# A change to a kernel

A Trainium2 kernel in raw Bass for eight cores. Each change is traced through the code before it is run; then its result is given, and at the end why.

## The inputs

From the reference program:

~~~python
kernel_name = 'mk_xattn_seq_d2_seqx_r8_d480f5'
~~~

The reference program's inputs, by name, type and shape, before any split over the cores:

~~~text
x: float32 [8, 256, 128]
ctx_1024: float32 [8, 256, 128]
fside_1x16xSxS2_0: float32 [1, 16, 256, 256]
mask_BxSxS2_bk1: bool [8, 256, 256]
mask_BxSxS2_bk0: bool [8, 256, 256]
L0_xattn_attn_2d_bias: float32 [1, 16, 256, 256]
L0_xattn_sa_wq: float32 [128, 128]
L0_xattn_sa_bq: float32 [128]
L0_xattn_sa_wk: float32 [128, 128]
L0_xattn_sa_bk: float32 [128]
L0_xattn_sa_wv: float32 [128, 128]
L0_xattn_sa_bv: float32 [128]
L0_xattn_sa_wo: float32 [128, 128]
L0_xattn_sa_bo: float32 [128]
L0_xattn_sa_g: float32 [128]
L0_xattn_sa_b: float32 [128]
L0_xattn_ca_wq: float32 [128, 128]
L0_xattn_ca_bq: float32 [128]
L0_xattn_ca_wk: float32 [128, 128]
L0_xattn_ca_bk: float32 [128]
L0_xattn_ca_wv: float32 [128, 128]
L0_xattn_ca_bv: float32 [128]
L0_xattn_ca_wo: float32 [128, 128]
L0_xattn_ca_bo: float32 [128]
L0_xattn_ca_g: float32 [128]
L0_xattn_ca_b: float32 [128]
L0_xattn_ff_w1: float32 [128, 512]
L0_xattn_ff_b1: float32 [512]
L0_xattn_ff_w2: float32 [512, 128]
L0_xattn_ff_b2: float32 [128]
L0_xattn_ff_g: float32 [128]
L0_xattn_ff_b: float32 [128]
L1_xattn_qn_w: float32 [128]
L1_xattn_qn_b: float32 [128]
L1_xattn_cn_w: float32 [128]
L1_xattn_cn_b: float32 [128]
L1_xattn_n2_w: float32 [128]
L1_xattn_n2_b: float32 [128]
L1_xattn_q_w: float32 [128, 128]
L1_xattn_kv_w: float32 [128, 256]
L1_xattn_proj_w: float32 [128, 128]
L1_xattn_proj_b: float32 [128]
L1_xattn_fc1_w: float32 [128, 512]
L1_xattn_fc1_b: float32 [512]
L1_xattn_fc2_w: float32 [512, 128]
L1_xattn_fc2_b: float32 [128]
~~~

## The kernel

This version passes the check below. Parts that the changes do not touch are left out, as marked.

~~~python
import concourse.bass as bass
from concourse import mybir
from contextlib import ExitStack
B, S, D, H, F = 8, 256, 128, 16, 512
P = 128
HD = D // H
KT = S // P
EPS = 1e-5
MASKED = -2.0 ** 100
SCALE = {"A": float(D) ** -0.5, "C": float(D) ** -0.5, "L": float(HD) ** -0.5}
CORES = 8
HALVES = S // P
NB = B * HALVES // CORES
JOBS = [("A", 0), ("C", 0), ("A", 1), ("C", 1), ("L", 0), ("L", 1)]
HG = 4
NG = H // HG
PAIR = 2
UNITS = H // PAIR
HALF_UNITS = UNITS // 2
N_UNITS = UNITS * len(JOBS)
QK = P + S
ALL, QUERIES, KEYS = slice(0, QK), slice(0, P), slice(P, QK)
PARTS = 4
Q_HI, Q_LO, K_HI, K_LO = slice(0, 2), slice(2, 4), slice(0, 4, 2), slice(1, 4, 2)
PACKS = {
# ... lines 26 to 32 left out
    "last": [("Lq", PARTS * D), ("Lo", D), ("fc1", F), ("fc2", F)],
}
UNDER = {"start1": ("last", 0), "start2": ("last", 2 * P)}
NC = F // P
COLUMN = {"Aq": 0, "Ak": 1, "Cq": 2, "Ck": 3, "b1": 4, "fc1_b": 8, "Av": 12, "Cv": 13, "gK": 14, "bK": 15,
          "gQ": 16, "bQ": 17, "gN": 18, "bN": 19, "lo_rows": 20, "q_lo": 21, "k_lo": 22,
          "first_q": 23, "first_k": 27}
VECTORS = ["Ao_b", "gA", "bA", "Co_b", "gC", "bC", "ff_b2", "gF", "bF", "Lo_b", "fc2_b"]
S_BANKS, T_BANKS, STAGE_BANKS = 3, 2, 2
LEAD_S, LEAD_M = 3, 3
N_SHIFTED = 5
N_PROBS = 2
WARM_UPS = 5
PLACES = {
    "tensor": {
        -3: [("first0", "A", 0), ("first1", "A", 0), ("first2", "A", 0)], -1: [("first3", "A", 0)],
        0.25: [("qk", "C", 0), ("v", "A", 0)], 1.25: [("v", "C", 0)], 1.5: [("qk", "A", 1)], 4.25: [("qk", "C", 1)],
        5.5: [("v", "C", 1)], 6.5: [("v", "A", 1)], 11: [("kT", "K", 0), ("fin", "A", 0)], 11.25: [("k", "L", 0)],
        12: [("oT", "A", 0)], 13.5: [("oproj", "A", 0)], 17.25: [("v", "L", 0)], 18.5: [("fin", "C", 0)],
        19.25: [("kT", "K", 1)], 20: [("oT", "C", 0), ("v", "L", 1), ("oproj", "C", 0)], 20.25: [("k", "L", 1)],
        22.25: [("ffT", "F", 0)], 23: [("ff1_1", "F", 0), ("ff1_0", "F", 0)], 24.25: [("ff2", "F", 0)],
        28.5: [("qT", "Q", 0)], 29: [("fin", "A", 1), ("q", "L", 0), ("oT", "A", 1), ("oproj", "A", 1)],
        33.25: [("fin", "C", 1)], 34.5: [("oT", "C", 1)], 35.25: [("oproj", "C", 1)], 37.25: [("ffT", "F", 1)],
        38.25: [("ff1_0", "F", 1), ("ff1_1", "F", 1)], 38.5: [("ff2", "F", 1)],
        40: [("fin", "L", 0), ("oT", "L", 0), ("qT", "Q", 1), ("q", "L", 1)], 42: [("oproj", "L", 0)],
        45.5: [("nT", "N", 0)], 47.5: [("fc1_1", "N", 0)],
        49: [("fc1_0", "N", 0), ("fin", "L", 1), ("oT", "L", 1), ("oproj", "L", 1), ("fc2", "N", 0), ("nT", "N", 1),
             ("fc1_0", "N", 1), ("fc1_1", "N", 1), ("fc2", "N", 1)],
    },
# ... lines 62 to 72 left out
    "vector": {
        -3: [("first0", "A", 0), ("first1", "A", 0), ("identity", "I", 0), ("parts0", "A", 0), ("parts1", "A", 0)],
        -2: [("first2", "A", 0), ("first3", "A", 0)], 0: [("parts2", "A", 0)],
        1: [("parts3", "A", 0), ("qk", "C", 0)], 4: [("qk", "A", 1), ("stats", "K", 0)], 6: [("qk", "C", 1)],
        8: [("norm", "K", 0)], 10: [("fin", "A", 0)], 12: [("k", "L", 0)], 13: [("oproj", "A", 0)],
        17: [("stats", "K", 1)], 18: [("norm", "K", 1)], 19: [("fin", "C", 0)],
        20: [("norm", "A", 0), ("oproj", "C", 0), ("norm", "C", 0)], 22: [("k", "L", 1), ("ff1_1", "F", 0)],
        25: [("ff2", "F", 0)], 26: [("norm", "F", 0), ("stats", "Q", 0), ("norm", "Q", 0)],
        29: [("fin", "A", 1), ("q", "L", 0), ("oproj", "A", 1)], 31: [("norm", "A", 1)], 34: [("fin", "C", 1)],
        36: [("oproj", "C", 1)], 38: [("norm", "C", 1), ("ff1_1", "F", 1), ("ff2", "F", 1), ("norm", "F", 1)],
        40: [("stats", "Q", 1), ("fin", "L", 0), ("norm", "Q", 1), ("q", "L", 1)], 43: [("oproj", "L", 0)],
        44: [("norm", "N", 0)], 48: [("fin", "L", 1)],
        49: [("oproj", "L", 1), ("norm", "N", 1), ("fc2", "N", 0), ("fc2", "N", 1)],
    },
    "gpsimd": {
        3: [("stats", "K", 0)], 11: [("resA", "A", 0)], 16: [("stats", "K", 1), ("resA", "A", 1)],
        18: [("oproj", "A", 0)], 19: [("norm", "A", 0), ("oproj", "C", 0)], 25: [("ff2", "F", 0)],
        26: [("stats", "Q", 0)], 28: [("oproj", "A", 1), ("norm", "F", 0)], 32: [("norm", "A", 1)],
        34: [("oproj", "C", 1)], 40: [("ff2", "F", 1), ("stats", "Q", 1)], 42: [("norm", "F", 1)],
        43: [("oproj", "L", 0)], 46: [("oproj", "L", 1)],
    },
}
KEEP_WARM = {("first2", "A", 0): 6, ("oproj", "C", 1): 1, ("q", "L", 1): 2, ("fc2", "N", 0): 3, ("oT", "L", 0): 5,
             ("v", "C", 1): 2, ("oproj", "L", 1): 4, ("k", "L", 0): 3, ("v", "A", 0): 3, ("oT", "L", 1): 4,
             ("fc1_0", "N", 0): 1}
TRANSFERS = [
    ("pack", "start"), ("pack", "start1"), ("row", "mask_A0"), ("pack", "start2"), ("pack", "values"), ("bias", "A", 0),
    ("bias", "A", 1), ("pack", "cross"), ("bias", "A", 2), ("bias", "A", 3), ("pack", "second"), ("row", "c0"),
    ("stack", "qk", "C", 0), ("bias", "C", 0), ("bias", "C", 1), ("bias", "C", 2), ("bias", "C", 3),
    ("stack", "qk", "A", 1), ("row", "vectors"), ("row", "x0"), ("row", "mask_A1"), ("row", "mask_L0"), ("pack", "late"),
    ("stack", "qk", "C", 1), ("row", "x1"), ("row", "c1"), ("stack", "k", "L", 0),
    ("stack", "k", "L", 1), ("row", "mask_L1"), ("pack", "last"),
]
SHIFTED_BY_SCALAR = [2, 3, 5, 11, 12, 16, 18, 19, 20, 23, 28, 31, 33, 35, 37, 39, 40, 43, 44, 46]
LEAD_A = 2
START = UNITS * JOBS.index(("L", 1))
AT_ONCE = (2 * JOBS.index(("C", 1)) + 1, 2 * JOBS.index(("L", 0)) + 1, 2 * JOBS.index(("L", 1)) + 1)
FIRST_STEP, LAST_STEP = -LEAD_S, N_UNITS + 1
IN_SCORE_BANKS = [("fc1_0", "N", 0), ("fc1_1", "N", 0)]
def agenda(engine, step):
    return PLACES[engine].get(step, [])
def number_stage_banks():
    places = PLACES["tensor"]
    uses = [use for step in sorted(places) for use in places[step] if use not in IN_SCORE_BANKS]
    return {use: (n % STAGE_BANKS, n // STAGE_BANKS) for n, use in enumerate(uses)} \
        | {use: (STAGE_BANKS + n, 0) for n, use in enumerate(IN_SCORE_BANKS)}
USES = number_stage_banks()
def unit_of(u):
    return u // UNITS, u % UNITS // HALF_UNITS, u % HALF_UNITS
def head(m, j, n):
    return (PAIR * m + n) * HG + j
def ahead(step, lead):
    units = range(step, step + lead + 1) if step == START else [step + lead]
    return [u for u in units if 0 <= u < N_UNITS and not step < START <= u]
def two_layers(nc: bass.Bass, t_packs, t_x, t_c, t_mask_a, t_mask_l, t_bias_a, t_bias_c, t_vectors, t_out):
    f32, f32r, bf16, u8 = mybir.dt.float32, mybir.dt.float32r, mybir.dt.bfloat16, mybir.dt.uint8
    ALU, ACT = mybir.AluOpType, mybir.ActivationFunctionType
    with ExitStack() as ctx:
        def sb(name, shape, dt=f32):
            return ctx.enter_context(nc.sbuf_tensor(name, shape, dt))
        def bank(name):
            return ctx.enter_context(nc.psum_tensor(name, [P, 512], f32))
        def sem(name):
            return ctx.enter_context(nc.semaphore(name))
        jobs = [f"{layer}{b}" for layer, b in JOBS]
        batches = range(NB)
        packs = {n: sb(f"pack_{n}", [P, sum(w for _, w in parts)]) for n, parts in PACKS.items() if n not in UNDER}
        packed = {}
        for n, parts in PACKS.items():
            at = 0
            if n in UNDER:
                over, first = UNDER[n]
                packs[n] = packs[over][:, first:first + sum(w for _, w in parts)]
            for part, width in parts:
                packed[part] = packs[n][:, at:at + width]
                at += width
        identity = packed["identity"]
        xT, cT = [packed[f"xT{b}"] for b in batches], [packed[f"cT{b}"] for b in batches]
        x_tok, c_tok = [sb(f"x_tok{b}", [P, D]) for b in batches], [sb(f"c_tok{b}", [P, KT, D]) for b in batches]
        mask8 = {f"{k}{b}": sb(f"mask8_{k}{b}", [P, S], u8) for k in "AL" for b in batches}
        mask = {f"{k}{b}": sb(f"mask_{k}{b}", [P, S], bf16) for k in "AL" for b in batches}
        bias = {"A": sb("bias_a", [P, UNITS, PAIR, S]), "C": sb("bias_c", [P, UNITS, PAIR, S])}
        vectors = sb("vectors", [P, len(VECTORS), D])
        identity16 = sb("identity16", [P, P], bf16)
        ones = sb("ones", [1, P])
        zeros = sb("zeros", [P, 512], bf16)
        warm_up, minus_half = sb("warm_up", [P, 1]), sb("minus_half", [P, KT])
        q_plain = {j: sb(f"q_plain_{j}", [P, P]) for j in jobs[1:] if j[0] in "AC"}
        qk_parts = {j: sb(f"qk_parts_{j}", [P, PARTS, QK], f32r) for j in jobs if j[0] in "AC"}
        for b in batches:
            qk_parts[f"L{b}"] = qk_parts[f"A{b}"]
        first_plain = packs["late"][:, 0:2 * QK].rearrange("p (n c) -> p n c", n=2)
        first_hi = packs["late"][:, 2 * QK:4 * QK].rearrange("p (n c) -> p n c", n=2).bitcast(f32r)
        q_hi = sb("q_hi", [P, NG, P], f32r)
        stacks = {j: sb(f"stacks_{j}", [P, NG, QK], f32r) for j in jobs if j[0] in "AC"}
        for b in batches:
            stacks[f"L{b}"] = stacks[f"A{b}"]
        values = {j: sb(f"values_{j}", [P, KT, H, HD + 1]) for j in jobs}
        neg_max = {j: sb(f"neg_max_{j}", [P, H]) for j in jobs}
        shifted = sb("shifted", [P, N_SHIFTED, PAIR, S])
        probsT = sb("probsT", [P, N_PROBS, HALF_UNITS, PAIR, KT, P])
        headsT = {j: sb(f"headsT_{j}", [P, NG, P]) for j in jobs}
        sums = {j: sb(f"sums_{j}", [P, H]) for j in jobs}
        inverse = {j: sb(f"inverse_{j}", [P, H]) for j in jobs}
        attended = {j: sb(f"attended_{j}", [P, H, HD]) for j in jobs}
        attendedT = {j: sb(f"attendedT_{j}", [P, P]) for j in jobs}
        residual = {j: sb(f"residual_{j}", [P, D]) for j in jobs}
        tiles = {"A": 1, "C": 1, "F": 1, "Q": 1, "K": KT, "N": 1}
        norms = [f"{k}{b}" for k in tiles for b in batches]
        summed = {n: sb(f"summed_{n}", [P, D]) for n in norms if n[0] in "ACFN"}
        stats = {n: sb(f"stats_{n}", [P, tiles[n[0]], 6]) for n in norms}
        mean_var = {n: sb(f"mean_var_{n}", [P, tiles[n[0]], 2]) for n in norms}
        rstd = {n: sb(f"rstd_{n}", [P, tiles[n[0]]]) for n in norms}
        centred = {n: sb(f"centred_{n}", [P, D]) for n in norms if n[0] in "ACF"}
# ... lines 187 to 190 left out
        def vec(name):
            return vectors[:, VECTORS.index(name), :]
        def column(name, n=0):
            return packed["columns"][:, COLUMN[name] + n:COLUMN[name] + n + 1]
# ... lines 195 to 197 left out
        stage_bank = [bank(f"stage_bank{n}") for n in range(STAGE_BANKS)] + score_bank[:len(IN_SCORE_BANKS)]
        scores_ready = sem("scores_ready")
        maxima_ready = sem("maxima_ready")
        shifted_ready = sem("shifted_ready")
        shifted_ready_act = sem("shifted_ready_act")
        turned = sem("turned")
        exps_ready = sem("exps_ready")
        heads_ready = sem("heads_ready")
        heads_copied = sem("heads_copied")
        stage_filled = [sem(f"stage_filled{n}") for n in range(len(stage_bank))]
        stage_read = [sem(f"stage_read{n}") for n in range(len(stage_bank))]
        first_hi_ready = sem("first_hi_ready")
        first_stacks = sem("first_stacks")
        hi_ready = {j: sem(f"hi_ready_{j}") for j in jobs}
        stacks_in = {j: [sem(f"stacks_in_{j}{g}") for g in range(NG)] for j in jobs}
        vector_steps = sem("vector_steps")
        variance_ready = {n: sem(f"variance_ready_{n}") for n in norms}
        rstd_ready = {n: sem(f"rstd_ready_{n}") for n in norms}
        centred_ready = {n: sem(f"centred_ready_{n}") for n in norms if n[0] in "ACF"}
        normed_ready = {n: sem(f"normed_ready_{n}") for n in norms}
        residual_ready = {j: sem(f"residual_ready_{j}") for j in jobs}
        base_ready = [sem(f"base_ready{b}") for b in batches]
        mask_ready = {n: sem(f"mask_ready_{n}") for n in mask}
        const_steps = sem("const_steps")
        query_bias = sem("query_bias")
        pads_ready = sem("pads_ready")
        load = {n: sem(f"load_{n}") for n in [*PACKS, "vectors"]}
        load |= {f"{n}{b}": sem(f"load_{n}{b}") for n in ("x", "c", "mask_A", "mask_L") for b in batches}
        bias_in = {k: [sem(f"bias_in_{k}{n}") for n in range(NG)] for k in "AC"}
        stored = sem("stored")
        def stage_taken(eng, use):
            at, before = USES[use]
            eng.wait_ge(stage_read[at], before + 1)
        def stage_full(eng, use):
            at, before = USES[use]
            eng.wait_ge(stage_filled[at], before + 1)
            return stage_bank[at], stage_read[at]
        def stage_free(eng, use):
            at, before = USES[use]
            if before:
                eng.wait_ge(stage_read[at], before)
            return stage_bank[at], stage_filled[at]
        def source_of(layer, b):
            return {"A": (xT[b], xT[b]), "C": (xT[b], cT[b])}[layer] if layer != "L" \
                else (normedT[f"Q{b}"][:], normedT[f"K{b}"][:])
        def hidden_tiles(stage):
            first = int(stage[-1]) * NC // 2
            return range(first, first + NC // 2)
        def weighed_at(u):
            half, at = divmod(u - HALF_UNITS, HALF_UNITS)
            if half < 0 or half >= 2 * len(JOBS):
                return None
            if half in AT_ONCE:
                return (half, range(PAIR * KT)) if at == 0 else None
            return (half, (2 * at, 2 * at + 1)) if at < 2 else None
        def shifted_heads(u):
            by_scalar = sum(v <= u for v in SHIFTED_BY_SCALAR)
            return PAIR * (u + 1) - by_scalar, by_scalar
        def run(step):
            for u in range(FIRST_STEP, LAST_STEP + 1):
                step(u)
        block = ctx.enter_context(nc.Block())
        @block.sync
        def _(sp):
            def get(to, source, name):
                sp.dma_start(to, source).then_inc(load[name], 16)
            def pack(name):
                if name in ("late", "last"):
                    sp.wait_ge(first_stacks, NG)
                get(packs[name][:, :], t_packs[name], name)
            def load_rows(name):
                to, source = {
                    "x": (lambda b: (x_tok[b][:], t_x[b])),
                    "c": (lambda b: (c_tok[b][:], t_c[b].rearrange("(t p) d -> p t d", p=P))),
                    "mask_A": (lambda b: (mask8[f"A{b}"][:], t_mask_a[b])),
                    "mask_L": (lambda b: (mask8[f"L{b}"][:], t_mask_l[b])),
                    "vector": (lambda b: (vectors[:], t_vectors.rearrange("(a n) d -> a n d", a=1)
                                          .broadcast_to([P, len(VECTORS), D]))),
                }[name[:-1]](0 if name == "vectors" else int(name[-1]))
                get(to, source, name)
            def stack(*use):
                stage_taken(sp, use)
                cols = KEYS if use[0] == "k" else ALL
                job = f"{use[1]}{use[2]}"
                if use[1] == "L":
                    sp.wait_ge(scores_ready, UNITS * (JOBS.index(("A", use[2])) + 1))
                for g in range(NG):
                    rows = slice(g * HG * HD, (g + 1) * HG * HD)
                    sp.dma_start(stacks[job][:, g, cols].bitcast(f32), qk_parts[job][rows, :, cols].bitcast(f32))\
                        .then_inc(stacks_in[job][g], 16)
            def load_bias(k, n):
                source = {"A": t_bias_a, "C": t_bias_c}[k]
                units = slice(2 * n, 2 * n + 2)
                sp.dma_start(bias[k][:, units, :, :], source[:, units, :, :]).then_inc(bias_in[k][n], 16)
            moves = {"pack": pack, "bias": load_bias, "stack": stack, "row": load_rows}
            for what, *of in TRANSFERS:
                moves[what](*of)
            for b in batches:
                stage_taken(sp, ("fc2", "N", b))
                sp.dma_start(t_out[b], base[b][:]).then_inc(stored, 16)
            sp.wait_ge(stored, NB * 16)
        @block.tensor
        def _(pe):
            def scores(u):
                i, m, j = unit_of(u)
                (layer, b), job = JOBS[i], jobs[i]
                out = score_bank[u % S_BANKS]
                if j == 0:
                    if layer == "L" and m == 0:
                        stage_taken(pe, ("q", layer, b))
                    for n in range(PAIR):
                        if i == 0:
                            pe.wait_ge(first_stacks, PAIR * m + n + 1)
                            continue
                        pe.wait_ge(stacks_in[job][PAIR * m + n], 16)
                if u >= S_BANKS:
                    pe.wait_ge(maxima_ready, PAIR * (u - S_BANKS + 1))
                if layer == "A":
                    if m == j == 0:
                        pe.wait_ge(const_steps, 4)
                        pe.wait_ge(mask_ready[job], 1)
                    pe.matmul(out[:], identity16[:], mask[job][:].unsqueeze(1).broadcast_to([P, PAIR, S]),
                              start=True, stop=False, skip_group_check=True)
                rows = slice(32 * j, 32 * j + 32)
                for n in range(PAIR):
                    g = PAIR * m + n
                    last = pe.matmul(out[:, n * S:(n + 1) * S], stacks[job][rows, g, 0:P], stacks[job][rows, g, P:QK],
                                     start=layer != "A", stop=True, skip_group_check=True)
                last.then_inc(scores_ready, 1)
            def turn(u):
                out = turn_bank[u % T_BANKS]
                by_pool, by_scalar = shifted_heads(u)
                pe.wait_ge(shifted_ready, by_pool)
                if u in SHIFTED_BY_SCALAR:
                    pe.wait_ge(shifted_ready_act, by_scalar)
                if u >= T_BANKS:
                    pe.wait_ge(exps_ready, u - T_BANKS + 1)
                for n in range(PAIR):
                    for kt in range(KT):
                        at = (n * KT + kt) * P
                        last = pe.transpose(out[:, at:at + P], shifted[:, u % N_SHIFTED, n, kt * P:(kt + 1) * P],
                                            identity)
                last.then_inc(turned, 1)
            def weigh_values(half, parts):
                i, m = divmod(half, 2)
                job = jobs[i]
                if 0 in parts:
                    pe.wait_ge(exps_ready, HALF_UNITS * (half + 1))
                    if half >= 2:
                        pe.wait_ge(heads_copied, half - 1)
                    if m == 0:
                        if i == 0:
                            pe.wait_ge(pads_ready, len(jobs) + 2)
                        stage_taken(pe, ("v", *JOBS[i]))
                for part in parts:
# ... lines 353 to 376 left out
            def project_first(out, g):
                for cols, which in ((QUERIES, "q"), (KEYS, "k")):
                    last = pe.matmul(out[:, cols], packed[f"{which}{g}"], xT[0][:, 0:cols.stop - cols.start],
                                     start=True, stop=True)
                return last
            def transposes(out, sources):
                for n, source in enumerate(sources):
                    last = pe.transpose(out[:, n * P:(n + 1) * P], source, identity)
                return last
            def dense(use):
# ... lines 387 to 396 left out
                if stage.startswith("first"):
                    pe.wait_ge(load["start"], 16)
                    if stage != "first0":
                        pe.wait_ge(load["start1" if stage == "first1" else "start2"], 16)
                elif stage in ("qk", "v") and k in "AC":
                    pe.wait_ge(load["start" if b == 0 else "second"], 16)
                    if k == "C":
                        pe.wait_ge(load["cross"], 16)
# ... lines 405 to 409 left out
                elif stage == "fin":
                    pe.wait_ge(heads_copied, 2 * JOBS.index((k, b)) + 2)
                elif stage in ("kT", "qT", "nT", "ffT"):
                    norm = f"C{b}" if stage == "ffT" else name
                    pe.wait_ge(normed_ready[norm], 1)
                else:
# ... lines 416 to 418 left out
                    for use_before in before[stage]:
                        stage_taken(pe, use_before)
                    pe.wait_ge(load["last" if k in "LN" else "late"], 16)
                if stage in ("qk", "q", "k", "v"):
                    last = project(out, use)
# ... lines 424 to 466 left out
        def _(dve):
            steps = [0]
            def noted(instruction):
                instruction.then_inc(vector_steps, 1)
                steps[0] += 1
            def settled():
                dve.wait_ge(vector_steps, steps[0])
            def maximum(u):
                i, m, j = unit_of(u)
                (layer, b), job = JOBS[i], jobs[i]
                if layer in "AC" and b == 0 and j % 2 == 0:
                    dve.wait_ge(bias_in[layer][u % UNITS // 2], 16)
                if layer == "L" and m == j == 0:
                    dve.wait_ge(mask_ready[job], 1)
                if u >= N_SHIFTED:
                    dve.wait_ge(turned, u - N_SHIFTED + 1)
                dve.wait_ge(scores_ready, u + 1)
                for n in range(PAIR):
                    h = head(m, j, n)
                    dve.tensor_tensor_reduce(
                        out=shifted[:, u % N_SHIFTED, n, :], in0=score_bank[u % S_BANKS][:, n * S:(n + 1) * S],
                        in1=mask[job][:] if layer == "L" else bias[layer][:, u % UNITS, n, :],
                        scale=-1.0, scalar=3.0e38, op0=ALU.add, op1=ALU.min,
                        accum_out=neg_max[job][:, h:h + 1]).then_inc(maxima_ready, 1)
            def rows_of(name):
                k, b = name[0], int(name[1:])
                if k == "K":
                    return lambda t: c_tok[b][:, t, :]
                return lambda t: normed[f"F{b}"][:, 0, :] if k == "Q" else summed[name][:]
# ... lines 496 to 508 left out
            def normalise(name):
                k = name[0]
                dve.wait_ge(rstd_ready[name], 1)
                if k in "ACF":
                    dve.wait_ge(centred_ready[name], 1)
                    last = dve.scalar_tensor_tensor(out=normed[name][:, 0, :], in0=centred[name][:], scalar=rstd[name][:],
                                                    in1=vec("b" + k), op0=ALU.mult, op1=ALU.add)
                else:
                    for t in range(tiles[k]):
                        last = dve.tensor_scalar(normed[name][:, t, :], rows_of(name)(t), mean_var[name][:, t, 0:1],
                                                 rstd[name][:, t:t + 1], ALU.subtract, ALU.mult)
                last.then_inc(normed_ready[name], 1)
            def dense(use):
                stage, k, b = use
                name = f"{k}{b}"
                if stage in ("qk", "k"):
# ... lines 525 to 527 left out
                    if stage == "qk":
                        dve.wait_ge(hi_ready[name], 1)
                        dve.tensor_tensor(parts[:, Q_LO, QUERIES],
                                          q_plain[name][:].unsqueeze(1).broadcast_to([P, 2, P]),
                                          parts[:, Q_HI, QUERIES].bitcast(f32), op=ALU.subtract)
                    dve.wait_ge(hi_ready[name], 2 if stage == "qk" else 1)
                    keys = source[:, KEYS].unsqueeze(1).broadcast_to([P, 2, S])
                    to, hi = parts[:, K_LO, KEYS], parts[:, K_HI, KEYS].bitcast(f32)
# ... lines 536 to 541 left out
                elif stage.startswith("first"):
                    g = int(stage[-1])
                    source, read = stage_full(dve, use)
                    if g == 0:
                        dve.wait_ge(query_bias, 1)
                    plain = first_plain[:, g % 2, :]
                    dve.tensor_scalar(plain[:, QUERIES], source[:, QUERIES], SCALE[k], column("first_q", g), ALU.mult,
                                      ALU.add)
                    dve.tensor_scalar(plain[:, KEYS], source[:, KEYS], column("first_k", g), None, ALU.add)\
                        .then_inc(read, 1)
                elif stage == "identity":
                    dve.wait_ge(load["values"], 16)
                    dve.tensor_copy(identity16[:], identity).then_inc(const_steps, 1)
                elif stage.startswith("parts"):
                    g = int(stage[-1])
                    stage_taken(dve, (f"first{g}", k, b))
                    dve.wait_ge(first_hi_ready, g + 1)
                    dve.tensor_tensor(stacks[name][:, g, :], first_plain[:, g % 2, :],
                                      first_hi[:, g % 2, :].bitcast(f32), op=ALU.subtract).then_inc(first_stacks, 1)
                elif stage == "q":
                    at, _ = USES[use]
                    dve.wait_ge(hi_ready[name], 2)
                    dve.wait_ge(scores_ready, UNITS * (JOBS.index(("A", b)) + 1))
                    dve.scalar_tensor_tensor(out=stacks[name][:, :, QUERIES],
                                             in0=stage_bank[at][:].rearrange("p (g q) -> p g q", g=NG),
                                             scalar=SCALE[k], in1=q_hi[:].bitcast(f32), op0=ALU.mult,
                                             op1=ALU.subtract).then_inc(stage_read[at], 1)
                elif stage == "fin":
                    source, read = stage_full(dve, use)
                    rows = source[:].rearrange("p (h c) -> p h c", h=H)
                    weighed = rows[:, :, HD]
                    if k == "A":
                        noted(dve.scalar_tensor_tensor(out=sums[name][:], in0=neg_max[name][:], scalar=-MASKED / 2,
                                                       in1=weighed, op0=ALU.is_lt, op1=ALU.mult))
                        settled()
                        weighed = sums[name][:]
                    noted(dve.reciprocal(inverse[name][:], weighed))
                    settled()
                    dve.tensor_tensor(attended[name][:], rows[:, :, 0:HD],
                                      inverse[name][:].unsqueeze(2).broadcast_to([P, H, HD]), op=ALU.mult)\
                        .then_inc(read, 1)
                elif stage == "oproj":
                    source, read = stage_full(dve, use)
                    dve.wait_ge(residual_ready[name], 1)
                    norm = f"N{b}" if k == "L" else name
                    total = dve.tensor_tensor(summed[norm][:], source[:, 0:D], residual[name][:], op=ALU.add)
                    total.then_inc(read, 1)
                    stage_taken(dve, use)
                    if k == "A" and b == 0:
                        dve.wait_ge(load["vectors"], 16)
                    statistics(norm)
# ... lines 593 to 598 left out
                elif stage == "ff2":
                    source, read = stage_full(dve, use)
                    dve.wait_ge(normed_ready[f"C{b}"], 1)
                    dve.scalar_tensor_tensor(out=summed[name][:], in0=source[:, 0:D], scalar=0.0,
                                             in1=normed[f"C{b}"][:, 0, :], op0=ALU.max, op1=ALU.add).then_inc(read, 1)
                    stage_taken(dve, use)
                    statistics(name)
                elif stage == "stats":
                    if k == "Q":
                        dve.wait_ge(normed_ready[f"F{b}"], 1)
                    else:
                        dve.wait_ge(load[f"c{b}"], 16)
                    statistics(name)
                elif stage == "norm":
                    normalise(name)
                elif stage == "fc2":
                    source, read = stage_full(dve, use)
                    dve.wait_ge(base_ready[b], 1)
                    dve.tensor_tensor(base[b][:], source[:, 0:D], base[b][:], op=ALU.add).then_inc(read, 1)
            def step(u):
                for use in agenda("vector", u):
                    dense(use)
                for v in ahead(u, LEAD_M):
                    maximum(v)
            dve.memset(zeros[:], 0.0).then_inc(const_steps, 1)
            dve.memset(ones[:], 1.0).then_inc(const_steps, 1)
            dve.memset(head_bank[:], 0.0).then_inc(const_steps, 1)
            dve.wait_ge(load["start"], 16)
            for name, count in (("first_q", NG), ("Aq", 1), ("Cq", 1)):
                at = packed["columns"][:, COLUMN[name]:COLUMN[name] + count]
                dve.tensor_scalar(at, at, SCALE["A"], None, ALU.mult).then_inc(query_bias, 1)
            run(step)
        @block.scalar
        def _(act):
            def exponentials(u):
                half, j = divmod(u, HALF_UNITS)
                act.wait_ge(turned, u + 1)
                if j == 0 and half >= N_PROBS:
                    act.wait_ge(heads_ready, half - N_PROBS + 1)
                act.activation(probsT[:, half % N_PROBS, j, :, :, :].rearrange("p n t q -> p (n t q)"),
                               turn_bank[u % T_BANKS][:], ACT.Exp).then_inc(exps_ready, 1)
            def shift(u):
                i, m, j = unit_of(u)
                h = head(m, j, 1)
                at = shifted[:, u % N_SHIFTED, 1, :]
                act.wait_ge(maxima_ready, PAIR * (u + 1))
                act.activation(at, at, ACT.Identity, bias=neg_max[jobs[i]][:, h:h + 1], scale=-1.0)\
                    .then_inc(shifted_ready_act, 1)
            def copy_heads(half):
                i, m = divmod(half, 2)
                groups = slice(PAIR * m, PAIR * (m + 1))
                act.wait_ge(heads_ready, half + 1)
                act.activation(headsT[jobs[i]][:, groups, :].rearrange("p g q -> p (g q)"),
                               head_bank[:, PAIR * m * P:PAIR * (m + 1) * P], ACT.Copy).then_inc(heads_copied, 1)
            def dense(use):
                stage, k, b = use
                name = f"{k}{b}"
                if stage in ("qk", "k"):
                    source, _ = stage_full(act, use)
                    if k == "L" and b:
                        for g in range(NG):
                            act.wait_ge(stacks_in[f"A{b}"][g], 16)
                    keys = source[:, KEYS].unsqueeze(1).broadcast_to([P, 2, S])
                    to = qk_parts[name][:, K_HI, KEYS]
                    if k == "L":
                        act.activation(to, keys, ACT.Copy).then_inc(hi_ready[name], 1)
                    else:
                        act.wait_ge(query_bias, 3)
                        queries = source[:, QUERIES]
                        act.activation(q_plain[name][:], queries, ACT.Identity, bias=column(k + "q"), scale=SCALE[k])
                        act.activation(qk_parts[name][:, Q_HI, QUERIES], queries.unsqueeze(1).broadcast_to([P, 2, P]),
                                       ACT.Identity, bias=column(k + "q"), scale=SCALE[k]).then_inc(hi_ready[name], 1)
                        act.activation(to, keys, ACT.Identity, bias=column(k + "k")).then_inc(hi_ready[name], 1)
                elif stage.startswith("parts"):
                    g = int(stage[-1])
                    stage_taken(act, (f"first{g}", k, b))
                    if g >= 2:
                        act.wait_ge(first_stacks, g - 1)
# ... lines 677 to 715 left out
            def step(u):
# ... lines 717 to 723 left out
                if u >= 0:
# ... lines 725 to 728 left out
                    for use in agenda("scalar", u + 0.5):
                        dense(use)
                    if weighed_at(u) and PAIR * KT - 1 in weighed_at(u)[1] and u != START:
                        copy_heads(weighed_at(u)[0])
            act.wait_ge(pads_ready, 1)
            act.activation(warm_up[:], warm_up[:], ACT.Exp)
            act.wait_ge(load["start"], 16)
            run(step)
        @block.gpsimd
        def _(pool):
            def shift(u):
                i, m, j = unit_of(u)
                for n in range(1 if u in SHIFTED_BY_SCALAR else PAIR):
                    h = head(m, j, n)
                    at = shifted[:, u % N_SHIFTED, n, :]
                    pool.wait_ge(maxima_ready, PAIR * u + n + 1)
                    pool.tensor_scalar(at, at, -1.0, neg_max[jobs[i]][:, h:h + 1], ALU.mult, ALU.add)\
                        .then_inc(shifted_ready, 1)
            def inverse_root(name):
                pool.wait_ge(variance_ready[name], 1)
                pool.tensor_tensor(rstd[name][:], mean_var[name][:, :, 1], minus_half[:, 0:tiles[name[0]]], op=ALU.pow)\
                    .then_inc(rstd_ready[name], 1)
            def dense(use):
                stage, k, b = use
                name = f"{k}{b}"
                if stage == "oproj":
                    inverse_root(f"N{b}" if k == "L" else name)
                    if k == "L":
                        pool.tensor_tensor(base[b][:], summed[f"N{b}"][:], vec("fc2_b"), op=ALU.add)\
                            .then_inc(base_ready[b], 1)
                elif stage in ("stats", "ff2"):
                    inverse_root(name)
                elif stage == "norm" and k in "AF":
                    job, its_bias = {"A": (f"C{b}", "Co_b"), "F": (f"L{b}", "Lo_b")}[k]
                    pool.wait_ge(normed_ready[name], 1)
                    pool.tensor_tensor(residual[job][:], normed[name][:, 0, :], vec(its_bias), op=ALU.add)\
                        .then_inc(residual_ready[job], 1)
                elif stage == "resA":
                    pool.wait_ge(load[f"x{b}"], 16)
                    pool.wait_ge(load["vectors"], 16)
                    pool.tensor_tensor(residual[name][:], x_tok[b][:], vec("Ao_b"), op=ALU.add)\
                        .then_inc(residual_ready[name], 1)
                elif stage == "widen":
                    widen(k, b)
            def widen(k, b):
                name = f"{k}{b}"
                pool.wait_ge(load[f"mask_{name}"], 16)
                pool.tensor_scalar(mask[name][:], mask8[name][:], MASKED, None, ALU.mult).then_inc(mask_ready[name], 1)
            def step(u):
                for use in agenda("gpsimd", u):
                    dense(use)
                for v in ahead(u, LEAD_M):
                    shift(v)
            pool.memset(warm_up[:], 0.0).then_inc(pads_ready, 1)
            pool.memset(minus_half[:], -0.5).then_inc(pads_ready, 1)
            for job in jobs:
                pool.memset(values[job][:, :, :, HD:HD + 1], 1.0).then_inc(pads_ready, 1)
            pool.wait_ge(pads_ready, len(jobs) + 2)
            widen("A", 0)
            run(step)
def kernel(**inputs):
    import numpy as np
    import concourse.bacc as bacc
    from concourse.bass_utils import run_bass_kernel_spmd
    a = {k: np.asarray(v) for k, v in inputs.items()}
    l0, l1 = "L0_xattn_", "L1_xattn_"
    kv = a[l1 + "kv_w"]
    def by_rows(w):
        return w.reshape(F // P, P, D).transpose(1, 0, 2).reshape(P, F)
    names = [l0 + n for n in ("sa_bq", "sa_bk", "ca_bq", "ca_bk", "ff_b1")] + [l1 + "fc1_b"] \
        + [l0 + n for n in ("sa_bv", "ca_bv")] + [l1 + n for n in ("cn_w", "cn_b", "qn_w", "qn_b", "n2_w", "n2_b")]
    part = np.arange(P) % PARTS
    lo_parts = [np.where(lo, at, 0.0).astype(np.float32)[None]
                for lo, at in ((part >= PARTS // 2, SCALE["L"]), (part >= PARTS // 2, 1.0), (part % 2 == 1, 1.0))]
    by_group = [np.repeat(a[l0 + n], PARTS).reshape(NG, P) for n in ("sa_bq", "sa_bk")]
    columns = np.concatenate([a[n].reshape(-1, P) for n in names] + lo_parts + by_group, axis=0).T
    rows = {"Ao_b": l0 + "sa_bo", "Co_b": l0 + "ca_bo", "Lo_b": l1 + "proj_b", "gA": l0 + "sa_g", "bA": l0 + "sa_b",
            "gC": l0 + "ca_g", "bC": l0 + "ca_b", "gF": l0 + "ff_g", "bF": l0 + "ff_b", "ff_b2": l0 + "ff_b2",
            "fc2_b": l1 + "fc2_b"}
    parts = {"columns": columns, "identity": np.eye(P, dtype=np.float32), "Lk": kv[:, :D], "Lv": kv[:, D:],
             "Lq": np.repeat(a[l1 + "q_w"], PARTS, axis=1), "Lo": a[l1 + "proj_w"], "w1": a[l0 + "ff_w1"],
             "w2": by_rows(a[l0 + "ff_w2"]), "fc1": a[l1 + "fc1_w"], "fc2": by_rows(a[l1 + "fc2_w"])}
    parts |= {k + n: a[f"{l0}{layer}_w{n}"] for k, layer in (("A", "sa"), ("C", "ca")) for n in "qkvo"}
    for g in range(NG):
        heads = slice(g * HG * HD, (g + 1) * HG * HD)
        parts |= {f"{n}{g}": np.repeat(a[f"{l0}sa_w{n}"][:, heads], PARTS, axis=1) for n in "qk"}
    vectors = np.stack([a[rows[n]] for n in VECTORS])
    def own_first(array, half, axis):
        parts = np.split(array, HALVES, axis=axis)
        return np.concatenate(parts[half:] + parts[:half], axis=axis)
    def by_units(array):
        return array.reshape(2, PAIR, HG, P, S).transpose(3, 0, 2, 1, 4).reshape(P, UNITS, PAIR, S)
    in_maps = []
    for core in range(CORES):
        first, half = core // HALVES * NB, core % HALVES
        own, q = slice(first, first + NB), slice(half * P, (half + 1) * P)
        for b in range(NB):
            parts[f"xT{b}"] = own_first(a["x"][first + b].T, half, 1)
            parts[f"cT{b}"] = a["ctx_1024"][first + b].T
        arrays = {"pack_" + n: np.concatenate([parts[part] for part, _ in members], axis=1)
                  for n, members in PACKS.items()}
        arrays |= {
            "x": a["x"][own, q], "c": a["ctx_1024"][own],
            "mask_self": own_first(a["mask_BxSxS2_bk1"][own, q], half, 2), "mask_cross": a["mask_BxSxS2_bk0"][own, q],
            "bias_self": by_units(own_first(a["fside_1x16xSxS2_0"][0][:, q], half, 2)),
            "bias_cross": by_units(a[l0 + "attn_2d_bias"][0][:, q]), "vectors": vectors,
        }
        in_maps.append({"in_" + n: np.ascontiguousarray(v) for n, v in arrays.items()})
    nc = bacc.Bacc("TRN2", target_bir_lowering=False, num_devices=CORES)
    args = [nc.dram_tensor(n, v.shape, mybir.dt.from_np(v.dtype), kind="ExternalInput").ap()
            for n, v in in_maps[0].items()]
    out = nc.dram_tensor("out", (NB, P, D), mybir.dt.float32, kind="ExternalOutput").ap()
    two_layers(nc, dict(zip(PACKS, args)), *args[len(PACKS):], out)
    r = run_bass_kernel_spmd(nc, in_maps, core_ids=list(range(CORES)))
    out = np.empty((B, S, D), dtype=np.float32)
    for core in range(CORES):
        first, half = core // HALVES * NB, core % HALVES
        out[first:first + NB, half * P:(half + 1) * P] = r.results[core]["out"]
    return out
~~~

## The check

Each version is built for the chip and then run in the instruction-level simulator with its race detector on. The run must end, and the outputs must be finite and agree with the reference within bounds. A version can fail by a data race, a semaphore race, a deadlock, NaN or inf, wrong values, a read of memory that it has not written, or a refusal by the build. The simulator fills memory that was never written with NaN and refuses most reads of bytes that still belong to an earlier tile.

## Change 1, to the kernel above

~~~diff
--- before.py
+++ after.py
@@ -42,6 +42,7 @@
 LEAD_S, LEAD_M = 3, 3
 N_SHIFTED = 5
 N_PROBS = 2
+HEADS_BUFFERS = 2
 WARM_UPS = 5
 PLACES = {
     "tensor": {
@@ -85,7 +86,10 @@
         49: [("oproj", "L", 1), ("norm", "N", 1), ("fc2", "N", 0), ("fc2", "N", 1)],
     },
     "gpsimd": {
-        3: [("stats", "K", 0)], 11: [("resA", "A", 0)], 16: [("stats", "K", 1), ("resA", "A", 1)],
+        3: [("stats", "K", 0)], 9: [("apart0", "A", 1)], 10: [("apart1", "A", 1)],
+        11: [("apart2", "A", 1), ("resA", "A", 0)], 12: [("apart3", "A", 1)], 13: [("apart0", "C", 1)],
+        14: [("apart1", "C", 1)], 15: [("apart2", "C", 1)],
+        16: [("apart3", "C", 1), ("stats", "K", 1), ("resA", "A", 1)],
         18: [("oproj", "A", 0)], 19: [("norm", "A", 0), ("oproj", "C", 0)], 25: [("ff2", "F", 0)],
         26: [("stats", "Q", 0)], 28: [("oproj", "A", 1), ("norm", "F", 0)], 32: [("norm", "A", 1)],
         34: [("oproj", "C", 1)], 40: [("ff2", "F", 1), ("stats", "Q", 1)], 42: [("norm", "F", 1)],
@@ -106,7 +110,8 @@
 SHIFTED_BY_SCALAR = [2, 3, 5, 11, 12, 16, 18, 19, 20, 23, 28, 31, 33, 35, 37, 39, 40, 43, 44, 46]
 LEAD_A = 2
 START = UNITS * JOBS.index(("L", 1))
-AT_ONCE = (2 * JOBS.index(("C", 1)) + 1, 2 * JOBS.index(("L", 0)) + 1, 2 * JOBS.index(("L", 1)) + 1)
+AT_ONCE = range(2 * len(JOBS))
+FIRST_APART, APART = 2, 2
 FIRST_STEP, LAST_STEP = -LEAD_S, N_UNITS + 1
 IN_SCORE_BANKS = [("fc1_0", "N", 0), ("fc1_1", "N", 0)]
 def agenda(engine, step):
@@ -155,6 +160,7 @@
         vectors = sb("vectors", [P, len(VECTORS), D])
         identity16 = sb("identity16", [P, P], bf16)
         ones = sb("ones", [1, P])
+        own_rows = sb("own_rows", [P, HG])
         zeros = sb("zeros", [P, 512], bf16)
         warm_up, minus_half = sb("warm_up", [P, 1]), sb("minus_half", [P, KT])
         q_plain = {j: sb(f"q_plain_{j}", [P, P]) for j in jobs[1:] if j[0] in "AC"}
@@ -167,11 +173,14 @@
         stacks = {j: sb(f"stacks_{j}", [P, NG, QK], f32r) for j in jobs if j[0] in "AC"}
         for b in batches:
             stacks[f"L{b}"] = stacks[f"A{b}"]
+        apart = [sb(f"queries_apart{n}", [P, NG, HG, P], f32r) for n in range(APART)]
+        queries_apart = {j: apart[n % APART] for n, j in enumerate(jobs[FIRST_APART:])}
         values = {j: sb(f"values_{j}", [P, KT, H, HD + 1]) for j in jobs}
         neg_max = {j: sb(f"neg_max_{j}", [P, H]) for j in jobs}
         shifted = sb("shifted", [P, N_SHIFTED, PAIR, S])
         probsT = sb("probsT", [P, N_PROBS, HALF_UNITS, PAIR, KT, P])
-        headsT = {j: sb(f"headsT_{j}", [P, NG, P]) for j in jobs}
+        heads_buffers = [sb(f"headsT{n}", [P, NG, P]) for n in range(HEADS_BUFFERS)]
+        headsT = {j: heads_buffers[n % HEADS_BUFFERS] for n, j in enumerate(jobs)}
         sums = {j: sb(f"sums_{j}", [P, H]) for j in jobs}
         inverse = {j: sb(f"inverse_{j}", [P, H]) for j in jobs}
         attended = {j: sb(f"attended_{j}", [P, H, HD]) for j in jobs}
@@ -221,6 +230,8 @@
         const_steps = sem("const_steps")
         query_bias = sem("query_bias")
         pads_ready = sem("pads_ready")
+        own_rows_ready = sem("own_rows_ready")
+        apart_ready = {j: sem(f"apart_ready_{j}") for j in jobs[FIRST_APART:]}
         load = {n: sem(f"load_{n}") for n in [*PACKS, "vectors"]}
         load |= {f"{n}{b}": sem(f"load_{n}{b}") for n in ("x", "c", "mask_A", "mask_L") for b in batches}
         bias_in = {k: [sem(f"bias_in_{k}{n}") for n in range(NG)] for k in "AC"}
@@ -303,13 +314,16 @@
                 (layer, b), job = JOBS[i], jobs[i]
                 out = score_bank[u % S_BANKS]
                 if j == 0:
-                    if layer == "L" and m == 0:
-                        stage_taken(pe, ("q", layer, b))
                     for n in range(PAIR):
                         if i == 0:
                             pe.wait_ge(first_stacks, PAIR * m + n + 1)
                             continue
                         pe.wait_ge(stacks_in[job][PAIR * m + n], 16)
+                if i >= FIRST_APART and m == 0:
+                    if layer == "L" and j == HG - 1:
+                        stage_taken(pe, ("q", layer, b))
+                    else:
+                        pe.wait_ge(apart_ready[job], j + 1)
                 if u >= S_BANKS:
                     pe.wait_ge(maxima_ready, PAIR * (u - S_BANKS + 1))
                 if layer == "A":
@@ -321,7 +335,11 @@
                 rows = slice(32 * j, 32 * j + 32)
                 for n in range(PAIR):
                     g = PAIR * m + n
-                    last = pe.matmul(out[:, n * S:(n + 1) * S], stacks[job][rows, g, 0:P], stacks[job][rows, g, P:QK],
+                    if i < FIRST_APART:
+                        query, key = stacks[job][rows, g, QUERIES], stacks[job][rows, g, KEYS]
+                    else:
+                        query, key = queries_apart[job][:, g, j, :], stacks[job][:, g, KEYS]
+                    last = pe.matmul(out[:, n * S:(n + 1) * S], query, key,
                                      start=layer != "A", stop=True, skip_group_check=True)
                 last.then_inc(scores_ready, 1)
             def turn(u):
@@ -561,11 +579,14 @@
                 elif stage == "q":
                     at, _ = USES[use]
                     dve.wait_ge(hi_ready[name], 2)
-                    dve.wait_ge(scores_ready, UNITS * (JOBS.index(("A", b)) + 1))
-                    dve.scalar_tensor_tensor(out=stacks[name][:, :, QUERIES],
-                                             in0=stage_bank[at][:].rearrange("p (g q) -> p g q", g=NG),
-                                             scalar=SCALE[k], in1=q_hi[:].bitcast(f32), op0=ALU.mult,
-                                             op1=ALU.subtract).then_inc(stage_read[at], 1)
+                    dve.wait_ge(scores_ready, UNITS * (jobs.index(name) - APART + 1))
+                    for j in range(HG):
+                        rows = slice(32 * j, 32 * j + 32)
+                        dve.scalar_tensor_tensor(out=queries_apart[name][rows, :, j, :],
+                                                 in0=stage_bank[at][rows, :].rearrange("p (g q) -> p g q", g=NG),
+                                                 scalar=SCALE[k], in1=q_hi[rows, :, :].bitcast(f32), op0=ALU.mult,
+                                                 op1=ALU.subtract)\
+                            .then_inc(stage_read[at] if j == HG - 1 else apart_ready[name], 1)
                 elif stage == "fin":
                     source, read = stage_full(dve, use)
                     rows = source[:].rearrange("p (h c) -> p h c", h=H)
@@ -623,6 +644,10 @@
             dve.memset(zeros[:], 0.0).then_inc(const_steps, 1)
             dve.memset(ones[:], 1.0).then_inc(const_steps, 1)
             dve.memset(head_bank[:], 0.0).then_inc(const_steps, 1)
+            dve.memset(own_rows[:], 0.0).then_inc(own_rows_ready, 1)
+            dve.wait_ge(own_rows_ready, 1)
+            for j in range(HG):
+                dve.memset(own_rows[32 * j:32 * j + 32, j:j + 1], 1.0).then_inc(own_rows_ready, 1)
             dve.wait_ge(load["start"], 16)
             for name, count in (("first_q", NG), ("Aq", 1), ("Cq", 1)):
                 at = packed["columns"][:, COLUMN[name]:COLUMN[name] + count]
@@ -648,6 +673,8 @@
                 i, m = divmod(half, 2)
                 groups = slice(PAIR * m, PAIR * (m + 1))
                 act.wait_ge(heads_ready, half + 1)
+                if m == 0 and i >= HEADS_BUFFERS:
+                    stage_full(act, ("fin", *JOBS[i - HEADS_BUFFERS]))
                 act.activation(headsT[jobs[i]][:, groups, :].rearrange("p g q -> p (g q)"),
                                head_bank[:, PAIR * m * P:PAIR * (m + 1) * P], ACT.Copy).then_inc(heads_copied, 1)
             def dense(use):
@@ -744,6 +771,12 @@
                     pool.wait_ge(maxima_ready, PAIR * u + n + 1)
                     pool.tensor_scalar(at, at, -1.0, neg_max[jobs[i]][:, h:h + 1], ALU.mult, ALU.add)\
                         .then_inc(shifted_ready, 1)
+            def set_apart(job, j):
+                for g in range(NG):
+                    pool.wait_ge(stacks_in[job][g], 16)
+                pool.wait_ge(own_rows_ready, HG + 1)
+                pool.tensor_scalar(queries_apart[job][:, :, j, :], stacks[job][:, :, QUERIES].bitcast(f32),
+                                   own_rows[:, j:j + 1], None, ALU.mult).then_inc(apart_ready[job], 1)
             def inverse_root(name):
                 pool.wait_ge(variance_ready[name], 1)
                 pool.tensor_tensor(rstd[name][:], mean_var[name][:, :, 1], minus_half[:, 0:tiles[name[0]]], op=ALU.pow)\
@@ -770,6 +803,8 @@
                         .then_inc(residual_ready[name], 1)
                 elif stage == "widen":
                     widen(k, b)
+                elif stage.startswith("apart"):
+                    set_apart(name, int(stage[-1]))
             def widen(k, b):
                 name = f"{k}{b}"
                 pool.wait_ge(load[f"mask_{name}"], 16)
~~~

### Trace

1. The hunks in order.
 - `HEADS_BUFFERS = 2`.
 - The gpsimd agenda gains apart0..3 for A1 (steps 9-12) and C1 (steps 13-16).
 - `AT_ONCE` becomes every half.
 - New buffers are `own_rows` [128,4], two `queries_apart` [128,4,4,128] f32r, and two `headsT` in place of six.
 - New semaphores are `own_rows_ready` and `apart_ready` for A1, C1, L0, L1.
 - PE `scores` gets new waits and 128-row operands for i>=2.
 - DVE `q` becomes four strip writes, and DVE also sets up `own_rows`.
 - ACT `copy_heads` gains a wait.
 - Pool gains `set_apart`.

2. Buffer mapping. `apart[n % APART]` over A1, C1, L0, L1 gives buffer 0 to A1 and L0, and buffer 1 to C1 and L1. `set_apart(job, j)` writes all 128 partitions and all four g at slot j, as stacks times column j of `own_rows`. Four calls fill the whole buffer. Strip 32j..32j+31 of slot j holds queries and the rest holds zero.

3. `own_rows`. The zero memset makes the semaphore 1. `dve.wait_ge(own_rows_ready, 1)` holds the four strip memsets, which bring it to 5. Pool waits for HG+1 = 5, so every byte is written first. Partition starts 0, 32, 64, 96 with 32 rows are quadrant starts.

4. `set_apart` operands. All are SBUF, the scalar is a [128,1] fp32 pointer, and the shapes are [128,4,128] on both sides. The source is complete because `stacks_in[job][g]` reaches 16 for all g. The values are finite, so a zero factor gives zero. Each Q7 core reads only its own partitions, and the inputs came from DVE and DMA behind waits. The f32r output of numbers already kept as f32r loses nothing. The Trainium skill does not say more about f32r on Pool.

5. Can PE read a slot before its write? A1, u=16 (m=0, j=0) waits `apart_ready_A1` >= 1, and u=19 waits 4. u=20..23 (m=1) follow on PE, and each slot covers all g. C1, u=24..27 does the same. The keys for m=1 still wait for `stacks_in` 2 and 3 at j==0. This closes.

6. L jobs on DVE. L0 waits `UNITS * (4 - 2 + 1)` = 24, so all A1 scores are done and buffer 0 is free. L1 waits 8*4 = 32, so C1 is done. Those scores themselves waited for `apart_ready` 4, so Pool's writes are ordered before DVE's as well. DVE writes only rows 32j of slot j, and the other 96 rows stay zero from A1 or C1. Slot, bank and `q_hi` strips start in one quadrant. Shapes are [32,4,128] throughout, and only in0 is PSUM.

7. L increments. j=0,1,2 raise `apart_ready` to 3, and j=3 raises `stage_read` once, as before. PE waits 1, 2, 3 and then `stage_taken(q)`. Can the next user of the stage bank collide with strips 0..2? The three earlier reads are ahead of j=3 on DVE, whose queue is strict FIFO; a VectorE instruction starts only once the pipe has emptied. No over-increment shows.

8. Arithmetic. The query is [128,128] and the key [128,256]. Off-strip products are zero times finite keys. The stack DMA writes all 128 partitions of each g, so no key row is unwritten. Bank use and start flags are unchanged: start for C and L clears bits only, and the n=0 half is already final. For A the mask matmul opens the group.

9. Does a stack DMA race with `set_apart`? `stack("k","L",1)` writes only KEYS of stacks A1 after `scores_ready` 24, while Pool reads QUERIES and finished before that value. Nothing printed still writes the L queries into stacks. The dropped wait of 24 for L1 is replaced by 32.

10. Pool ordering and cycles. apart0 A1 at Pool step 9 needs the A1 stack DMA, which needs DVE step 4. PE first needs it at step 13 (u=16, lead 3). C1's stack DMA sits behind `pack late`, which needs only `first_stacks` 4. DVE takes qk C1 at step 6, and PE needs C1 at step 21 against Pool steps 13-16. L0's q runs on PE and DVE at step 29, with u=31 issued at step 28, so 24 is reachable. L1 at step 40 needs 32, which is earlier. No cycle.

11. `AT_ONCE`. `weighed_at(4)` is now (0, range(4)), `weighed_at(5)` is None, `weighed_at(24)` is (5, range(4)), and `weighed_at(48)` is unchanged. The wait `exps_ready` 4*(half+1) already applied at at==0, so asking for all parts adds none. The body of `weigh_values` is partly left out, but passing halves 7, 9 and 11 use range(4).

12. Can PE write `head_bank` for half h while ACT copies half h-1 from the same bank? The printed wait covers only half h-2. Copy h-1 is issued at ACT step 4h. Weighing h waits for `exps_ready` 4h+4, the exponential of u=4h+3. The copy's place puts that exponential later on ACT, whose queue is FIFO. The ACT step is partly left out. At START, half 9 was already at once. This closes as far as printed.

13. `headsT` sharing. A1 reuses A0's buffer: half 4 at ACT step 20 waits for `stage_filled` of fin A0 (PE step 11). Half 6 at 28 waits for fin C0 (18.5), half 8 at 36 for fin A1 (29), and half 10 at 44 for fin C1 (33.25). All are earlier on PE, so there is neither overwrite nor cycle. The m=1 copies follow on ACT.

14. Space. The change adds 16384 + 16 - 8192 = 8208 B. Packs by their member names are 5407 columns = 21628 B. Tokens, masks, bias, vectors and constants up to q_plain bring 69528. qk_parts, q_hi, stacks and apart bring 137112. Values, neg_max, shifted and probsT bring 171032. headsT, sums, inverse, attended, attendedT and residual bring 185112. Summed, statistics and centred bring 192784. The limit is about 212,800, leaving about 20,000 for the unprinted declarations (lines 187-190). normed at full size is 7168, normedT about 5120 and base 1024, leaving about 6,700 for the MLP hidden tiles. Two of those (4096) fit and four (8192) miss by about 1.5 KB. The lines are left out, so the total cannot be closed. This is the open risk.

15. Weighing. No printed line shows a race, a deadlock, a wrong count or an unwritten read. The riskiest access is DVE's strip write into a buffer A1 or C1 used, closed by `dve.wait_ge(scores_ready, UNITS * (jobs.index(name) - APART + 1))`. A refusal for space stays possible. The forecast is a pass.

Verdict before the run: it passes the check (chance of passing: 70 in 100).

### Result

The version passed the check. It also gave the right result on a Trainium2 chip.

## Why change 1 passed

A near version failed with a data race:

~~~text
RaceCondition: Serialization hazard (Pool instruction with Q7 core 2 reading SBUF partitions 32-47 then Pool instruction with Q7 core 0 reading SBUF partitions 32-47): the earlier instruction is Pool instruction #39 and engine Pool is only synchronized with Pool instructions through #32 when the current instruction issues; two Q7 cores both reading, or both writing, the same 16 SBUF partitions at the same time can corrupt data and hang the Pool engine (seen on trn2 hardware). Make the Pool engine wait for the earlier instruction's completion before it issues the current one.
Earlier instruction:
[cut]
~~~

From that version to this one (the hunks that bear on the fault; 4 others are left out):

~~~diff
--- before.py
+++ after.py
@@ -161,4 +161,5 @@
         identity16 = sb("identity16", [P, P], bf16)
         ones = sb("ones", [1, P])
+        own_rows = sb("own_rows", [P, HG])
         zeros = sb("zeros", [P, 512], bf16)
         warm_up, minus_half = sb("warm_up", [P, 1]), sb("minus_half", [P, KT])
@@ -647,4 +645,8 @@
             dve.memset(ones[:], 1.0).then_inc(const_steps, 1)
             dve.memset(head_bank[:], 0.0).then_inc(const_steps, 1)
+            dve.memset(own_rows[:], 0.0).then_inc(own_rows_ready, 1)
+            dve.wait_ge(own_rows_ready, 1)
+            for j in range(HG):
+                dve.memset(own_rows[32 * j:32 * j + 32, j:j + 1], 1.0).then_inc(own_rows_ready, 1)
             dve.wait_ge(load["start"], 16)
             for name, count in (("first_q", NG), ("Aq", 1), ("Cq", 1)):
@@ -773,7 +775,7 @@
                 for g in range(NG):
                     pool.wait_ge(stacks_in[job][g], 16)
-                rows = slice(32 * j, 32 * j + 32)
-                pool.tensor_copy(queries_apart[job][rows, :, j, :], stacks[job][rows, :, QUERIES].bitcast(f32))\
-                    .then_inc(apart_ready[job], 1)
+                pool.wait_ge(own_rows_ready, HG + 1)
+                pool.tensor_scalar(queries_apart[job][:, :, j, :], stacks[job][:, :, QUERIES].bitcast(f32),
+                                   own_rows[:, j:j + 1], None, ALU.mult).then_inc(apart_ready[job], 1)
             def inverse_root(name):
                 pool.wait_ge(variance_ready[name], 1)
~~~

The easiest place to break is the new Pool work in `set_apart`, placed among Pool's unwaited `shift` instructions. The deciding rule comes from the message: Q7 cores are counted from the operand's start partition, and two cores must not both read, or both write, the same 16 partitions at once.

The near version copied `stacks[job][rows, :, QUERIES]` with `rows = slice(32 * j, 32 * j + 32)`. At j = 1 core 0 serves partitions 32-47. In a 128-partition instruction from partition 0, core 2 serves them. The message shows that pair, with Pool synchronized only through #32 while the earlier instruction is #39. That earlier one is cut; it is likely a full-width `shift`, since apart0's 32 rows use only cores 0 and 1.

The passing line reads `stacks[job][:, :, QUERIES]`, writes `queries_apart[job][:, :, j, :]` and selects the strip through `own_rows[:, j:j + 1]`. All printed Pool compute operands then start at partition 0, so core k always holds 16k to 16k+15 and needs no wait on its neighbour. The multiply also writes the off-strip zeros, so nothing else has to zero `queries_apart`. `pool.wait_ge(own_rows_ready, HG + 1)` makes all five `own_rows` writes precede the read.

The trace in hindsight. The forecast was right. Step 4 decided it with "Each Q7 core reads only its own partitions", but it never asked about an overlapping Pool neighbour, and step 15 ranked a DVE write as riskiest. Step 7 is false in "a VectorE instruction starts only once the pipe has emptied": the Trainium skill's VectorE page says an op that is not held starts earlier. Strips 1 to 3 are held, because each starts in another quadrant than the strip before it, so j=3 still starts only after strips 0 to 2 have finished; strip 0 need not be held. The byte sums recount, 8208 added and 192784 subtotal, but step 14's pack columns, `normedT`, `base` and hidden tiles rest on left-out lines. Steps 11 and 12 also lean on left-out lines, in `weigh_values` and the ACT step. The result settles the space doubt of step 14 and, for this run, the `head_bank` order of step 12.

To carry over. When a Pool instruction on a partition strip is placed among full-width Pool instructions with no completion wait, map each Q7 core from the operand's start partition and look for two cores on the same 16. Keeping every operand at start partition 0 and masking with a per-partition scalar avoids the overlap.
